# Expert phase reworked: transposed gate/up matmuls from per-slot weight copies, a shorter slot pipeline, and expert weights loaded during the attention loop

A Trainium2 kernel in raw Bass, reviewed for correctness before it was run.

## The reference

~~~python
import numpy as np
import jax
import jax.numpy as jnp
def _softmax(x, axis=-1):
    return jax.nn.softmax(x, axis=axis)
def _gelu(x):
    return jax.nn.gelu(x, approximate=True)
def _silu(x):
    return jax.nn.silu(x)
def _sigmoid(x):
    return jax.nn.sigmoid(x)
def _layernorm(x, axis=-1, eps=1e-05):
    m = jnp.mean(x, axis=axis, keepdims=True)
    v = jnp.var(x, axis=axis, keepdims=True)
    return (x - m) / jnp.sqrt(v + eps)
def _scatter_add(tgt, idx, src, axis=0):
    return tgt.at[idx].add(src)
def _segment_sum(src, seg, n):
    return jax.ops.segment_sum(src, seg, n)
kernel_name = 'mk_prb_d1_jaxref_r8_53a8ca'
def setup_inputs(seed: int=0):
    np.random.seed(seed)
    _w = jnp.asarray
    def _L0_attn_setup():
        import math
        import jax, jax.numpy as jnp
        import numpy as np
        B, T, C, H = (1, 512, 128, 16)
        HD = C // H
        def get_slopes(n):
            def pow2(n):
                start = 2 ** (-2 ** (-(math.log2(n) - 3)))
                return [start * start ** i for i in range(n)]
            if math.log2(n).is_integer():
                return pow2(n)
            cp2 = 2 ** math.floor(math.log2(n))
            return pow2(cp2) + get_slopes(2 * cp2)[0::2][:n - cp2]
        key = jax.random.key(seed)
        ks = jax.random.split(key, 5)
        x = jax.random.normal(ks[0], (B, T, C), dtype=jnp.float32)
        mk = lambda k: 0.02 * jax.random.normal(k, (C, C), dtype=jnp.float32)
        return {'x': x, 'Wq': mk(ks[1]), 'bq': jnp.zeros((C,), jnp.float32), 'Wk': mk(ks[2]), 'bk': jnp.zeros((C,), jnp.float32), 'Wv': mk(ks[3]), 'bv': jnp.zeros((C,), jnp.float32), 'Wo': 0.02 / math.sqrt(24) * jax.random.normal(ks[4], (C, C), dtype=jnp.float32), 'bo': jnp.zeros((C,), jnp.float32)}
    _L0_attn_in = _L0_attn_setup()
    def _L0_ffn_setup():
        import jax, jax.numpy as jnp
        import numpy as np
        D_MODEL = 128
        HIDDEN = 512
        NUM_EXPERTS = 8
        TOP_K = 2
        DEPTH = 12
        DEPTH_SCALE = 1.0 / np.sqrt(DEPTH)
        key = jax.random.key(seed)
        k_x, k_r, k_g, k_u, k_d = jax.random.split(key, 5)
        s_in = 1.0 / np.sqrt(D_MODEL)
        s_hid = 1.0 / np.sqrt(HIDDEN)
        return {'x': jax.random.normal(k_x, (2, 256, D_MODEL), dtype=jnp.float32), 'Wr': jax.random.normal(k_r, (D_MODEL, NUM_EXPERTS), dtype=jnp.float32) * s_in, 'Wg': jax.random.normal(k_g, (NUM_EXPERTS, D_MODEL, HIDDEN), dtype=jnp.float32) * s_in, 'Wu': jax.random.normal(k_u, (NUM_EXPERTS, D_MODEL, HIDDEN), dtype=jnp.float32) * s_in, 'Wd': jax.random.normal(k_d, (NUM_EXPERTS, HIDDEN, D_MODEL), dtype=jnp.float32) * s_hid}
    _L0_ffn_in = _L0_ffn_setup()
    _d = {'L0_attn_x': _L0_attn_in['x'], 'L0_attn_Wq': _L0_attn_in['Wq'], 'L0_attn_bq': _L0_attn_in['bq'], 'L0_attn_Wk': _L0_attn_in['Wk'], 'L0_attn_bk': _L0_attn_in['bk'], 'L0_attn_Wv': _L0_attn_in['Wv'], 'L0_attn_bv': _L0_attn_in['bv'], 'L0_attn_Wo': _L0_attn_in['Wo'], 'L0_attn_bo': _L0_attn_in['bo'], 'L0_ffn_Wr': _L0_ffn_in['Wr'], 'L0_ffn_Wg': _L0_ffn_in['Wg'], 'L0_ffn_Wu': _L0_ffn_in['Wu'], 'L0_ffn_Wd': _L0_ffn_in['Wd']}
    _x0 = _d['L0_attn_x']
    _d['L0_attn_x'] = jax.random.normal(jax.random.fold_in(jax.random.key(seed), 1), (4, 1024, 128), dtype=_x0.dtype)
    del _x0
    return _d
def reference(L0_attn_x, L0_attn_Wq, L0_attn_bq, L0_attn_Wk, L0_attn_bk, L0_attn_Wv, L0_attn_bv, L0_attn_Wo, L0_attn_bo, L0_ffn_Wr, L0_ffn_Wg, L0_ffn_Wu, L0_ffn_Wd):
    def _L0_attn_ref(x, Wq, bq, Wk, bk, Wv, bv, Wo, bo):
        import math
        import jax, jax.numpy as jnp
        import numpy as np
        B, T, C, H = (1, 512, 128, 16)
        HD = C // H
        def get_slopes(n):
            def pow2(n):
                start = 2 ** (-2 ** (-(math.log2(n) - 3)))
                return [start * start ** i for i in range(n)]
            if math.log2(n).is_integer():
                return pow2(n)
            cp2 = 2 ** math.floor(math.log2(n))
            return pow2(cp2) + get_slopes(2 * cp2)[0::2][:n - cp2]
        b, t, c = x.shape
        proj = lambda W, bias: (x @ W + bias).reshape(b, t, H, HD).transpose(0, 2, 1, 3)
        q, k, v = (proj(Wq, bq), proj(Wk, bk), proj(Wv, bv))
        scale = 1.0 / jnp.sqrt(jnp.asarray(HD, x.dtype))
        attn = jnp.einsum('bhqd,bhkd->bhqk', q, k) * scale
        slopes = jnp.asarray(get_slopes(H), dtype=x.dtype)
        alibi = -slopes[:, None, None] * (t - 1 - jnp.arange(t, dtype=x.dtype))[None, None, :]
        attn = attn + alibi
        causal = jnp.tril(jnp.ones((t, t), dtype=bool))[None, None]
        attn = jnp.where(causal, attn, jnp.finfo(x.dtype).min)
        p = jax.nn.softmax(attn, axis=-1)
        out = jnp.einsum('bhqk,bhkd->bhqd', p, v).transpose(0, 2, 1, 3).reshape(b, t, c)
        return out @ Wo + bo
    def _L0_ffn_ref(x, Wr, Wg, Wu, Wd):
        import jax, jax.numpy as jnp
        import numpy as np
        D_MODEL = 128
        HIDDEN = 512
        NUM_EXPERTS = 8
        TOP_K = 2
        DEPTH = 12
        DEPTH_SCALE = 1.0 / np.sqrt(DEPTH)
        B, T, C = x.shape
        flat_x = x.reshape(-1, C)
        logits = flat_x @ Wr
        top_vals, top_idx = jax.lax.top_k(logits, TOP_K)
        rw = jax.nn.softmax(top_vals.astype(jnp.float32), axis=-1).astype(x.dtype)
        combine = jnp.sum(rw[..., None] * jax.nn.one_hot(top_idx, NUM_EXPERTS, dtype=x.dtype), axis=1)
        g = jnp.einsum('nc,ech->neh', flat_x, Wg)
        u = jnp.einsum('nc,ech->neh', flat_x, Wu)
        h = jax.nn.silu(g) * u
        eo = jnp.einsum('neh,ehc->nec', h, Wd) * DEPTH_SCALE
        out = jnp.einsum('ne,nec->nc', combine, eo)
        return out.reshape(B, T, C)
    x = L0_attn_x
    xn = _layernorm(x, axis=-1)
    x = x + _L0_attn_ref(xn, L0_attn_Wq, L0_attn_bq, L0_attn_Wk, L0_attn_bk, L0_attn_Wv, L0_attn_bv, L0_attn_Wo, L0_attn_bo) + _L0_ffn_ref(xn, L0_ffn_Wr, L0_ffn_Wg, L0_ffn_Wu, L0_ffn_Wd)
    return x
_drawn_inputs = setup_inputs
def setup_inputs(seed=0):
    import zlib
    import numpy as np
    out = dict(_drawn_inputs(seed))
    spreads = {'L0_attn_bq': (0.0, 0.8),
     'L0_attn_bk': (0.0, 0.8),
     'L0_attn_bv': (0.0, 0.8),
     'L0_attn_bo': (0.0, 0.1)}
    factors = {'L0_attn_Wq': 8.0, 'L0_attn_Wk': 8.0, 'L0_attn_Wv': 8.0, 'L0_attn_Wo': 8.0}
    for name, (base, spread) in spreads.items():
        noise = np.random.default_rng([zlib.crc32(name.encode()), seed]).standard_normal(out[name].shape)
        drawn = base * np.exp(spread * noise) if base else spread * noise
        out[name] = jnp.asarray(drawn.astype(out[name].dtype))
    for name, factor in factors.items():
        out[name] = (out[name] * factor).astype(out[name].dtype)
    return out
~~~

## The kernel before

This version passed the check below.

Parts that the change does not touch are left out, as marked.

~~~python
import numpy as np
import concourse.bass as bass
from concourse import mybir
from contextlib import ExitStack
fp32 = mybir.dt.float32
bf16 = mybir.dt.bfloat16
i32 = mybir.dt.int32
u32 = mybir.dt.uint32
u16 = mybir.dt.uint16
ALU = mybir.AluOpType
ACT = mybir.ActivationFunctionType
AX = mybir.AxisListType
P = 128
B, T, C = 4, 1024, 128
H, HD = 16, 8
N = B * T
NT = N // P
BT = T // P
HG = 4
NHG = H // HG
G = B * NHG
HALF = T // 2
QT = HALF // P
PARTS = 3
SPLIT = PARTS * PARTS * HD
ROW_ONE = SPLIT
ROW_ZERO = ROW_ONE + PARTS
ROW_MAX = 99
ROWS = ROW_MAX + PARTS
STEP = 5
STEPS = (P - 1) // STEP
ROWS_DIAG = ROWS + STEPS
E, TOPK, HID = 8, 2, 512
HC = HID // P
SLOT_TILES = N * TOPK // P + E
ROW = C + 2
PAD = 8
NEG = -3.0e38
EPS = 1e-5
DEPTH_SCALE = 1.0 / np.sqrt(12)
UNITS = 12
SEQ0 = UNITS * HG + 1
SEQ = UNITS * HG + 2
# ... lines 44 to 77 left out
def constants(nc):
# ... lines 79 to 83 left out
    alibi = np.tile(parts, (B, 1, 1, 1))
# ... lines 85 to 100 left out
def build(nc, x, Wq, bq, Wk, bk, Wv, bv, Wo, bo, Wr, Wg, Wu, Wd, out):
    alibi, eye, causal, before, fixed_q, fixed_k = [t.ap() for t in constants(nc)]
    q_split = nc.dram_tensor("q_split", [G, HG, (2 * PARTS - 1) * HD, T], bf16).ap()
    k_split = nc.dram_tensor("k_split", [G, HG, PARTS * HD, T], bf16).ap()
    slots = nc.dram_tensor("slots", [SLOT_TILES * P, ROW], fp32).ap()
    routed = nc.dram_tensor("routed", [N * TOPK + PAD * P, C], fp32).ap()
    ctx = ExitStack()
    with ctx:
        def sb(name, shape, dt=fp32):
            return ctx.enter_context(nc.sbuf_tensor(name, shape, dt))
        def sem(name):
            return ctx.enter_context(nc.semaphore(name))
        def sems(name, n=2):
            return [sem(f"{name}{i}") for i in range(n)]
        ps = ctx.enter_context(nc.psum_tensor("ps", [P, 8, HALF], fp32))
# ... lines 116 to 125 left out
        full = [weights[:, 5 * T:6 * T], weights[:, 6 * T:7 * T]]
        rest = [weights[:, 7 * T:8 * T], weights[:, 8 * T:9 * T]]
        prob_sb = sb("prob_sb", [P, 2 * HG * HALF])
        prob = [prob_sb[:, i * HG * HALF:(i + 1) * HG * HALF].rearrange("p (c t) -> p c t", c=HG) for i in range(2)]
        split = [a.bitcast(bf16).rearrange("p (s i t) -> p s i t", s=2, i=PARTS)
                 for a in (weights[:, 9 * T:12 * T], prob_sb[:, 0:3 * T])]
        qs = [sb(f"qs{i}", [ROWS_DIAG, 2, HG, HALF], bf16) for i in range(2)]
        ks = [sb(f"ks{i}", [ROWS_DIAG, 2, HG, HALF], bf16) for i in range(2)]
# ... lines 134 to 136 left out
        junk = [sb(f"junk{i}", [P, HALF], bf16) for i in range(2)]
        ident = sb("ident", [P, P])
        before_sb = sb("before_sb", [P, P], bf16)
        ones_bf = sb("ones_bf", [P, P], bf16)
# ... lines 141 to 154 left out
        rt = [sb(f"rt{i}", [P, NT * E]) for i in range(6)]
        mask_bf = sb("mask_bf", [P, NT * E], bf16)
        rs = sb("rs", [P, 5, NT])
        ex = sb("ex", [P, 6, E])
        exi = sb("exi", [P, 2, E], i32)
        eidx = sb("eidx", [P, NT * E])
        meta = sb("meta", [P, NT, TOPK, 3])
        tile_no = sb("tile_no", [1, SLOT_TILES])
        owner = sb("owner", [1, SLOT_TILES * E])
        owner_f = sb("owner_f", [1, SLOT_TILES])
        owner_i = sb("owner_i", [1, SLOT_TILES], i32)
        stage = [sb(f"stage{i}", [P, ROW]) for i in range(2)]
        stage_idx = [sb(f"stage_idx{i}", [P, 1], u32) for i in range(2)]
        padrow = sb("padrow", [P, PAD, ROW])
        row_in = [sb(f"row_in{i}", [P, ROW]) for i in range(4)]
        row_t = [sb(f"row_t{i}", [P, P]) for i in range(2)]
        gate = [sb(f"gate{i}", [P, HID]) for i in range(2)]
        hid = [sb(f"hid{i}", [P, HID]) for i in range(2)]
        hid_t = [sb(f"hid_t{i}", [P, HID]) for i in range(2)]
        y_out = [sb(f"y_out{i}", [P, C]) for i in range(2)]
        y_idx = [sb(f"y_idx{i}", [P, 1], u32) for i in range(4)]
        heads = ot
        at_sb = hid
        xres = gate
        xbo = hid_t
        yres = [prob_sb[:, i * 2 * HALF:(i + 1) * 2 * HALF] for i in range(2)]
        fin = [prob_sb[:, (4 + i) * HALF:(5 + i) * HALF] for i in range(2)]
        s_const, s_bias, s_fixed, s_ones, s_pad, s_padded, s_iota = [sem("s_" + n) for n in (
            "const", "bias", "fixed", "ones", "pad", "padded", "iota")]
        s_x, s_rest, s_part2, s_part3, s_split = [sems("s_" + n) for n in ("x", "rest", "part2", "part3", "split")]
        s_xc, s_sq, s_var, s_std, s_ln, s_xn, s_xt_ps, s_xt, s_qk_ps, s_qk, s_v_ps, s_v, s_lg_ps, s_lg = [
            sem("s_" + n) for n in ("xc", "sq", "var", "std", "ln", "xn", "xt_ps", "xt", "qk_ps", "qk", "v_ps", "v",
                                    "lg_ps", "lg")]
        s_rt, s_gap, s_gap_exp, s_mask, s_count, s_meta, s_owner, s_weights = [sem("s_" + n) for n in (
            "rt", "gap", "gap_exp", "mask", "count", "meta", "owner", "weights")]
        s_load = [sems(f"s_load{i}_") for i in range(2)]
        s_chunk = sem("s_chunk")
        s_read = sem("s_read")
        s_mx = sem("s_mx")
        s_mpart = sem("s_mpart")
        s_mt = sem("s_mt")
        s_mrow = sems("s_mrow")
        s_score = sem("s_score")
        s_exp = sem("s_exp")
        s_causal = sem("s_causal")
        s_vcopy = sem("s_vcopy")
        s_pv = sem("s_pv")
        s_ocopy = sem("s_ocopy")
        s_ot = sem("s_ot")
        s_rden = sem("s_rden")
        s_norm = sem("s_norm")
        s_staged = sem("s_staged")
        s_scatter = sems("s_scatter")
        s_heads, s_at_ps, s_at, s_wo, s_xbo, s_res = [sem("s_" + n) for n in ("heads", "at_ps", "at", "wo", "xbo", "res")]
        s_xres = sems("s_xres")
        s_row = sems("s_row", 4)
        s_row_ps, s_row_t, s_gate_ps, s_up_ps, s_gate, s_hid, s_hid_ps, s_hid_t, s_y_ps, s_y, s_yidx = [
            sem("s_" + n) for n in ("row_ps", "row_t", "gate_ps", "up_ps", "gate", "hid", "hid_ps", "hid_t", "y_ps",
                                    "y", "yidx")]
        s_routed = sems("s_routed")
        s_yres = sems("s_yres")
        s_acc, s_fin = sem("s_acc"), sem("s_fin")
        s_out = sems("s_out")
        block = ctx.enter_context(nc.Block())
        CONST = 12 * 16
        GROUP_LOAD = 7 * 16
        def wait_apart(eng, waited, count):
            eng.wait_ge(waited, count.v())
            if count.i is not None:
                eng.nop(nofuse=True)
        def loop_of_groups(eng, step, last):
            with eng.Fori(0, last // 2) as i:
                for k in range(2):
                    step(Count(1 + k, i, 2))
        def loop_of_slots(eng, step):
            for s in range(4):
                step(Count(s))
            with eng.Fori(0, SLOT_TILES // 4 - 2) as i:
                for k in range(4):
                    step(Count(4 + k, i, 4))
            for s in range(SLOT_TILES - 4, SLOT_TILES):
                step(Count(s))
        def turn0(g):
            return g * SEQ + SEQ0
# ... lines 239 to 242 left out
        def _(sp):
            for b in range(2):
                sp.dma_start(xb[b].rearrange("p (j c) -> p j c", c=C),
                             x[b].rearrange("(j p) c -> p j c", p=P)).then_inc(s_x[b], 16)
            for dst, src in ((ident[:, :], eye), (wq_sb[:, :], Wq), (wk_sb[:, :], Wk), (wv_sb[:, :], Wv),
                             (wo_sb[:, :], Wo), (wr_sb[:, :], Wr), (before_sb[:, :].bitcast(u16), before),
                             (causal_sb[:, :], causal),
# ... lines 250 to 258 left out
            sp.wait_ge(s_pad, 2)
            for i in range(SLOT_TILES // PAD):
                sp.dma_start(slots[i * PAD * P:(i + 1) * PAD * P, :].rearrange("(j p) c -> p j c", p=P),
                             padrow[:, :, :]).then_inc(s_padded, 16)
# ... lines 263 to 268 left out
            for b in range(B):
                if b + 2 < B:
                    next_tokens(b + 2)
                for s, dst in enumerate((q_split, k_split)):
                    sp.wait_ge(s_part3[s], b + 1)
                    mine = dst[b * NHG:(b + 1) * NHG].rearrange("g h r t -> (g h) r t")
# ... lines 275 to 279 left out
            def load(g, hf):
                par = g % 2
                gi = g.v()
                lo = hf * HALF
                done = s_load[par][hf]
                for i in range(PARTS):
                    rows = slice(i * PARTS * HD, (i + 1) * PARTS * HD)
                    sp.dma_start(qs[par][rows, hf, :, :],
                                 q_split[bass.ds(gi, 1), :, i * HD:(i + PARTS) * HD, lo:lo + HALF]
                                 .rearrange("g h r t -> r (g h) t")).then_inc(done, 16)
                    sp.dma_start(ks[par][rows, hf, :, :],
                                 k_split[bass.ds(gi, 1), :, :, lo:lo + HALF]
                                 .rearrange("g h r t -> r (g h) t")).then_inc(done, 16)
                sp.dma_start(ks[par][ROW_ONE:ROW_ZERO, hf, :, :].bitcast(u16),
                             alibi[bass.ds(gi, 1), :, :, lo:lo + HALF]
                             .rearrange("g i h t -> i (g h) t")).then_inc(done, 16)
            def place_maxima(g, hf):
                sp.wait_ge(s_mt, (g * 2 + (hf + 1)).v())
                for i in range(PARTS):
                    dst = qs[g % 2][ROW_MAX + i:ROW_MAX + i + 1, hf, :, :].rearrange("p h t -> p (h t)")
                    sp.dma_start(dst.rearrange("p (m t) -> p m t", t=P), mt[hf][:, i, :]).then_inc(s_mrow[hf], 16)
            sp.wait_ge(s_fixed, 4 * 16)
            for g in range(2):
                for hf in range(2):
                    load(Count(g), hf)
            place_maxima(Count(0), 0)
            def step(g, loads=True, maxima=True):
                place_maxima(g, 1)
                if maxima:
                    place_maxima(g + 1, 0)
                if loads:
                    sp.wait_ge(s_score, (g * 24 + 16).v())
                    load(g + 2, 0)
                    sp.wait_ge(s_score, (g * 24 + 24).v())
                    load(g + 2, 1)
            step(Count(0))
            loop_of_groups(sp, step, G - 4)
            sp.wait_ge(s_lg_ps, B)
            for e in range(E):
                sp.dma_start(wg_sb[:, e * HID:(e + 1) * HID], Wg[e]).then_inc(s_weights, 16)
                sp.dma_start(wu_sb[:, e * HID:(e + 1) * HID], Wu[e]).then_inc(s_weights, 16)
                sp.dma_start(wd_sb[:, e * HID:(e + 1) * HID].rearrange("p (j c) -> p j c", c=C),
                             Wd[e].rearrange("(j p) c -> p j c", p=P)).then_inc(s_weights, 16)
            step(Count(G - 3))
            step(Count(G - 2), loads=False)
            step(Count(G - 1), loads=False, maxima=False)
            for n in range(NT // QT):
                if n >= 2:
                    sp.wait_ge(s_xbo, n - 1)
                b, hf = divmod(n, 2)
                sp.dma_start(xres[n % 2][:, :].rearrange("p (j c) -> p j c", c=C),
                             x[b, hf * HALF:(hf + 1) * HALF].rearrange("(j p) c -> p j c", p=P)
                             ).then_inc(s_xres[n % 2], 16)
            sp.wait_ge(s_padded, 16 * (SLOT_TILES // PAD))
            for r in range(TOPK):
                sp.wait_ge(s_scatter[r], 16 * NT)
            def rows(s):
                if s.a or s.c >= 4:
                    sp.wait_ge(s_y, (s + -3).v())
                    sp.wait_ge(s_yidx, (s + -3).v())
                at = s.v() * P if s.a == 0 else s.i * (s.a * P) + s.c * P
                sp.dma_start(row_in[s % 4][:, :], slots[bass.ds(at, P), :]).then_inc(s_row[s % 4], 16)
            for s in range(4):
                rows(Count(s))
            with sp.Fori(1, SLOT_TILES // 4) as i:
                for k in range(4):
                    rows(Count(k, i, 4))
            for r in range(TOPK):
                sp.wait_ge(s_routed[r], 16 * (SLOT_TILES // 2))
            for n in range(NT // QT):
                if n >= 2:
# ... lines 351 to 355 left out
        def _(pool):
            nc.gpsimd.memset(padrow[:, :, :], 0.0).then_inc(s_pad, 1)
            pool.wait_ge(s_pad, 1)
            nc.gpsimd.iota(padrow[:, :, C + 1], pattern=[[P, PAD]], base=N * TOPK, channel_multiplier=1,
                           allow_small_or_imprecise_dtypes=True).then_inc(s_pad, 1)
            nc.gpsimd.memset(ones_bf[:, :], 1.0).then_inc(s_ones, 1)
            for i in range(2):
# ... lines 363 to 366 left out
            nc.gpsimd.iota(eidx[:, :], pattern=[[0, NT], [1, E]], base=0, channel_multiplier=0,
                           allow_small_or_imprecise_dtypes=True).then_inc(s_iota, 1)
            nc.gpsimd.iota(tile_no[:, :], pattern=[[1, SLOT_TILES]], base=0, channel_multiplier=0,
                           allow_small_or_imprecise_dtypes=True).then_inc(s_iota, 1)
            nc.gpsimd.iota(meta[:, :, :, 1], pattern=[[TOPK * P, NT], [1, TOPK]], base=0, channel_multiplier=TOPK,
                           allow_small_or_imprecise_dtypes=True).then_inc(s_iota, 1)
            for b in range(B):
                parts = split[b % 2][:, 1]
# ... lines 375 to 390 left out
            pool.wait_ge(s_meta, 1)
            pool.wait_ge(s_padded, 16 * (SLOT_TILES // PAD))
            def scatter(g, k, r):
                n = g * 2 + k
                gi = g.v()
                if g.a or n.c >= 1:
                    wait_apart(pool, s_scatter[r], n * 16)
                nc.gpsimd.tensor_copy(stage[r][:, 0:C], xn[:, bass.ds(gi * (2 * C) + k * C, C)]).then_inc(s_staged, 1)
                mine = meta[:, bass.ds(gi * 2 + k, 1), r, :].rearrange("p a m -> p (a m)")
                nc.gpsimd.tensor_copy(stage[r][:, C:ROW], mine[:, 0:2]).then_inc(s_staged, 1)
                nc.gpsimd.tensor_copy(stage_idx[r][:, :], mine[:, 2:3]).then_inc(s_staged, 1)
                wait_apart(pool, s_staged, n * 6 + (3 * r + 3))
                pool.indirect_dma_start(slots[:, :], bass.IndirectOffsetOnAxis(ap=stage_idx[r][:, :], axis=0),
                                        stage[r][:, :], None).then_inc(s_scatter[r], 16)
            def step(g, values=True):
                if values:
                    if g.a or g.c:
# ... lines 408 to 431 left out
            def put(s):
                pool.wait_ge(s_yidx, (s + 1).v())
                wait_apart(pool, s_y, s + 1)
                pool.indirect_dma_start(routed[:, :], bass.IndirectOffsetOnAxis(ap=y_idx[s % 4][:, :], axis=0),
                                        y_out[s % 2][:, :], None).then_inc(s_routed[s % 2], 16)
            loop_of_slots(pool, put)
        @block.scalar
        def _(act):
# ... lines 440 to 473 left out
            def take_out(g, hf):
                act.wait_ge(s_pv, (g * UNITS + (4 if hf == 0 else UNITS)).v())
                nc.scalar.copy(ot[hf][:, :], ps[:, 6 + hf, :]).then_inc(s_ocopy, 1)
            def step(g):
                for u in range(UNITS):
                    q0 = prob_unit(u)[2]
                    n = HALF - q0
                    if g.a or g.c or u >= 2:
                        act.wait_ge(s_pv, (g * UNITS + (u - 1)).v())
                    for pair in range(2):
                        act.wait_ge(s_score, (g * 24 + (2 * u + pair + 1)).v())
                        nc.scalar.activation(prob[u % 2][:, 2 * pair:2 * pair + 2, 0:n],
                                             ps[:, 2 * pair:2 * pair + 2, 0:n], ACT.Exp).then_inc(s_exp, 1)
                    if u == 0 and (g.a or g.c):
                        take_out(g + -1, 1)
                    if u == 4:
                        take_out(g, 0)
            step(Count(0))
            loop_of_groups(act, step, G - 2)
            step(Count(G - 1))
            take_out(Count(G - 1), 1)
            for n in range(NT // QT):
# ... lines 496 to 499 left out
            def copy_row(s):
                act.wait_ge(s_row_ps, (s + 1).v())
                nc.scalar.copy(row_t[s % 2][:, :], ps[:, 4 + s % 2, 0:P]).then_inc(s_row_t, 1)
            def silu(s):
                act.wait_ge(s_gate_ps, (s + 1).v())
                if s.a or s.c >= 2:
                    act.wait_ge(s_hid, (s + -1).v())
                nc.scalar.activation(gate[s % 2][:, :], ps[:, s % 2, :], ACT.Silu).then_inc(s_gate, 1)
            def weigh(s):
                act.wait_ge(s_y_ps, (s + 1).v())
                if s.a or s.c >= 2:
                    act.wait_ge(s_routed[s % 2], (s // 2 * 16).v())
                nc.scalar.activation(y_out[s % 2][:, :], ps[:, 4 + s % 2, P:2 * P], ACT.Copy,
                                     scale=row_in[s % 4][:, C:C + 1]).then_inc(s_y, 1)
            act.wait_ge(s_res, NT // QT)
            copy_row(Count(0))
            silu(Count(0))
            copy_row(Count(1))
            def expert(s):
                peeled = not s.a
                if not peeled or s.c + 1 < SLOT_TILES:
                    silu(s + 1)
                if not peeled or s.c >= 1:
                    weigh(s + -1)
                if not peeled or s.c + 2 < SLOT_TILES:
                    copy_row(s + 2)
            loop_of_slots(act, expert)
            weigh(Count(SLOT_TILES - 1))
            for n in range(NT // QT):
                act.wait_ge(s_fin, n + 1)
                b, hf = divmod(n, 2)
                act.dma_start(out[b, hf * HALF:(hf + 1) * HALF].rearrange("(j p) c -> p j c", p=P),
                              fin[n % 2].rearrange("p (j c) -> p j c", c=C)).then_inc(s_out[n % 2], 16)
            for i in range(2):
                act.wait_ge(s_out[i], 16 * (NT // QT // 2))
        @block.vector
        def _(dve):
            chain = [0]
            def link(ins):
                chain[0] += 1
                ins.then_inc(s_ln, 1)
                dve.wait_ge(s_ln, chain[0])
            inv, var, std, r, t = [stat[:, i, :] for i in range(5)]
            def col(a):
                return a.unsqueeze(2).to_broadcast([P, BT, C])
            def tiles(a):
# ... lines 546 to 571 left out
            def values(b):
                dve.wait_ge(s_v_ps, b + 1)
                dst = vall[:, b * T:(b + 1) * T].rearrange("p (g j c) -> p j g c", g=NHG, j=BT)
                for i in range(2):
                    for j in range(4):
                        last = nc.vector.tensor_tensor(
                            dst[:, 4 * i + j],
                            ps[:, 6 + i, j * P:(j + 1) * P].rearrange("p (g c) -> p g c", g=NHG),
                            bv_row[:, :].rearrange("p (g c) -> p g c", g=NHG), ALU.add)
                    last.then_inc(s_v, 1)
                dve.wait_ge(s_lg_ps, b + 1)
                nc.vector.tensor_copy(logits[:, b * BT * E:(b + 1) * BT * E], ps[:, 0, 0:BT * E]).then_inc(s_lg, 1)
# ... lines 584 to 638 left out
            for k, pick in enumerate((pick1, pick2)):
                link(nc.vector.tensor_tensor(work, pick, pos, ALU.mult))
                last = nc.vector.tensor_reduce(meta[:, :, k, 2], work, AX.X, ALU.add)
                if k == 0:
                    link(last)
            last.then_inc(s_meta, 1)
            own = owner[:, :].rearrange("p (n e) -> p n e", e=E)
            link(nc.vector.tensor_tensor(own, ex[0:1, 2, :].unsqueeze(1).to_broadcast([1, SLOT_TILES, E]),
                                         tile_no[:, :].unsqueeze(2).to_broadcast([1, SLOT_TILES, E]), ALU.is_le))
            link(nc.vector.tensor_reduce(owner_f[:, :], own, AX.X, ALU.add))
            nc.vector.tensor_scalar(owner_i[:, :], owner_f[:, :], float(E - 1), None, ALU.min).then_inc(s_owner, 1)
            def read_chunk(g, turn, u, h):
                qt, kh, n, diagonal = max_unit(u)
# ... lines 652 to 697 left out
            split_maxima(Count(0), 0, Count(UNITS * HG))
            def step(g, ahead=True):
                turn = turn0(g)
                for u in range(UNITS):
# ... lines 702 to 704 left out
                    if u == 0:
                        split_maxima(g, 1, turn + (MT1_TURN if ahead else 0))
                    if u == 2 and (g.a or g.c):
                        divide(g + -1, 1)
                    if u == 4 and ahead:
# ... lines 710 to 712 left out
                if ahead:
                    join_maxima(g + 1, turn + SEQ)
            step(Count(0))
            loop_of_groups(dve, step, G - 2)
            step(Count(G - 1), ahead=False)
            divide(Count(G - 1), 1)
            for r in range(TOPK):
                dve.wait_ge(s_scatter[r], 16 * NT)
            dve.wait_ge(s_norm, 2 * G)
            def gather_heads(n):
                b, hf = divmod(n, 2)
                if n >= 2:
                    dve.wait_ge(s_at_ps, n - 1)
                src = attn[:, b * T:(b + 1) * T].rearrange("p (g j c) -> p j g c", g=NHG, j=BT)
                dst = heads[n % 2][:, :].rearrange("p (j g c) -> p j g c", j=QT, g=NHG)
                nc.vector.tensor_copy(dst, src[:, hf * QT:(hf + 1) * QT]).then_inc(s_heads, 1)
            gather_heads(0)
            for n in range(NT // QT):
                if n + 1 < NT // QT:
                    gather_heads(n + 1)
                dve.wait_ge(s_wo, n + 1)
                dve.wait_ge(s_xbo, n + 1)
                nc.vector.tensor_tensor(xn[:, n * HALF:(n + 1) * HALF], ps[:, 2 + n % 2, :], xbo[n % 2][:, :],
                                        ALU.add).then_inc(s_res, 1)
            def multiply(s):
                dve.wait_ge(s_gate, (s + 1).v())
                dve.wait_ge(s_up_ps, (s + 1).v())
                if s.a or s.c >= 2:
                    dve.wait_ge(s_hid_ps, (s + -1).v())
                nc.vector.tensor_tensor(hid[s % 2][:, :], ps[:, 2 + s % 2, :], gate[s % 2][:, :],
                                        ALU.mult).then_inc(s_hid, 1)
            def expert(s):
                peeled = not s.a
                if not peeled or s.c + 1 < SLOT_TILES:
                    multiply(s + 1)
                dve.wait_ge(s_hid_ps, (s + 1).v())
                if not peeled or s.c >= 2:
                    dve.wait_ge(s_y_ps, (s + -1).v())
                nc.vector.tensor_copy(hid_t[s % 2][:, :], ps[:, 6 + s % 2, :]).then_inc(s_hid_t, 1)
                dve.wait_ge(s_row[s % 4], (s // 4 * 16 + 16).v())
                if not peeled or s.c >= 4:
                    dve.wait_ge(s_routed[s % 2], (s // 2 * 16 + -16).v())
                nc.vector.tensor_copy(y_idx[s % 4][:, :], row_in[s % 4][:, C + 1:C + 2]).then_inc(s_yidx, 1)
            multiply(Count(0))
            loop_of_slots(dve, expert)
            for n in range(NT // QT):
                dve.wait_ge(s_yres[n % 2], 16 * (n // 2 + 1))
                y = yres[n % 2].rearrange("p (j r c) -> p j r c", r=TOPK, c=C)
                mine = tiles(xn[:, n * HALF:(n + 1) * HALF])
                nc.vector.tensor_tensor(mine, mine, y[:, :, 0, :], ALU.add).then_inc(s_acc, 1)
                dve.wait_ge(s_acc, n + 1)
                if n >= 2:
                    dve.wait_ge(s_out[n % 2], 16 * (n // 2))
                nc.vector.tensor_tensor(tiles(fin[n % 2]), mine, y[:, :, 1, :], ALU.add).then_inc(s_fin, 1)
        @block.tensor
        def _(pe):
            pe.wait_ge(s_const, CONST)
            for b in range(B):
                pe.wait_ge(s_xn, b + 1)
                if b:
                    pe.wait_ge(s_xt, 2 * b)
                    pe.wait_ge(s_lg, b)
                for j in range(BT):
                    last = nc.tensor.transpose(ps[:, j // 4, (j % 4) * P:(j % 4 + 1) * P],
                                               xn[:, b * T + j * C:b * T + (j + 1) * C], ident[:, :])
                    if j % 4 == 3:
                        last.then_inc(s_xt_ps, 1)
                pe.wait_ge(s_xt, 2 * b + 2)
                for s, w in enumerate((wq_sb, wk_sb)):
                    if b:
                        pe.wait_ge(s_qk, 4 * (b - 1) + 2 * s + 2)
                    for i in range(2):
                        last = nc.tensor.matmul(ps[:, 2 + 2 * s + i, :], w[:, :],
                                                xt[b % 2][:, i * HALF:(i + 1) * HALF], start=True, stop=True)
                    last.then_inc(s_qk_ps, 1)
                if b:
                    pe.wait_ge(s_v, 2 * b)
                for j in range(BT):
                    last = nc.tensor.matmul(ps[:, 6 + j // 4, (j % 4) * P:(j % 4 + 1) * P],
                                            xt[b % 2][:, j * P:(j + 1) * P], wv_sb[:, :], start=True, stop=True)
                last.then_inc(s_v_ps, 1)
                for j in range(BT):
                    last = nc.tensor.matmul(ps[:, 0, j * E:(j + 1) * E], xt[b % 2][:, j * P:(j + 1) * P],
                                            wr_sb[:, :], start=True, stop=True)
                last.then_inc(s_lg_ps, 1)
            pe.wait_ge(s_mask, 1)
            pe.wait_ge(s_ones, 1)
            nc.tensor.matmul(ps[:, 0, 0:NT * E], before_sb[:, :], mask_bf[:, :], start=True, stop=True)
            nc.tensor.matmul(ps[:, 1, 0:NT * E], ones_bf[:, :], mask_bf[:, :], start=True, stop=True
                             ).then_inc(s_count, 1)
            def chunk(g, turn, u, h):
# ... lines 804 to 806 left out
                nc.tensor.matmul(ps[:, 4 + turn % 2, 0:n],
                                 qs[g % 2][0:ROW_MAX, qt // QT, h, (qt % QT) * P:(qt % QT + 1) * P],
                                 ks[g % 2][0:ROW_MAX, kh, h, 0:n], start=True, stop=True).then_inc(s_chunk, 1)
            def wait_stacks(g, u):
                if u in (0, 4):
                    pe.wait_ge(s_load[g % 2][u // 4], (g // 2 * GROUP_LOAD + GROUP_LOAD).v())
            def transpose_maxima(src, turn):
                pe.wait_ge(s_read, (turn + -1).v())
                nc.tensor.transpose(ps[0:HG * QT, 4 + turn % 2, 0:P], src, ident[:, :]).then_inc(s_chunk, 1)
            def scores(g, u, pair):
                hf, kt, q0, diagonal = prob_unit(u)
# ... lines 818 to 822 left out
                for h in (2 * pair, 2 * pair + 1):
                    for rows, lo, hi in pieces:
                        if lo < hi:
                            last = nc.tensor.matmul(ps[:, h, lo - q0:hi - q0],
                                                    ks[g % 2][0:rows, kt // QT, h, (kt % QT) * P:(kt % QT + 1) * P],
                                                    qs[g % 2][0:rows, hf, h, lo:hi], start=True, stop=True)
                last.then_inc(s_score, 1)
            def products(g, u, piece):
                hf, kt, q0, diagonal = prob_unit(u)
# ... lines 832 to 849 left out
                if hi == HALF:
                    last.then_inc(s_pv, 1)
            def transpose_result(g, hf):
                pe.wait_ge(s_ocopy, (g * 2 + (hf + 1)).v())
                for j in range(QT):
                    last = nc.tensor.transpose(ps[:, 6 + hf, j * P:(j + 1) * P], ot[hf][:, j * P:(j + 1) * P],
                                               ident[:, :])
                last.then_inc(s_ot, 1)
            pe.wait_ge(s_ones, 5)
            pe.wait_ge(s_fixed, 4 * 16)
# ... lines 860 to 866 left out
            for pair in range(2):
                scores(Count(0), 0, pair)
            def step(g, ahead=True):
                turn = turn0(g)
                for u in range(UNITS):
# ... lines 872 to 884 left out
                    if u == 0:
                        pe.wait_ge(s_mx, (g + 1).v())
                        transpose_maxima(mx_all[:, :], turn + (MT1_TURN if ahead else 0))
                    if u == 2 and (g.a or g.c):
                        transpose_result(g + -1, 1)
                    if u == 4 and ahead:
                        pe.wait_ge(s_read, (turn + (chunk_turn(3, HG - 1) + 1)).v())
                        transpose_maxima(mx[:, 0, :], turn + MT0_TURN)
                    if u == 6:
                        transpose_result(g, 0)
            step(Count(0))
            loop_of_groups(pe, step, G - 2)
            step(Count(G - 1), ahead=False)
            transpose_result(Count(G - 1), 1)
            for n in range(NT // QT):
# ... lines 900 to 904 left out
                for j in range(QT):
                    last = nc.tensor.transpose(ps[:, n % 2, j * P:(j + 1) * P], heads[n % 2][:, j * P:(j + 1) * P],
                                               ident[:, :])
                last.then_inc(s_at_ps, 1)
                pe.wait_ge(s_at, n + 1)
                if n >= 2:
                    pe.wait_ge(s_res, n - 1)
                for j in range(QT):
                    last = nc.tensor.matmul(ps[:, 2 + n % 2, j * P:(j + 1) * P],
                                            at_sb[n % 2][:, j * P:(j + 1) * P], wo_sb[:, :], start=True, stop=True)
                last.then_inc(s_wo, 1)
            pe.wait_ge(s_owner, 1)
            pe.wait_ge(s_weights, 3 * E * 16)
            pe.wait_ge(s_res, NT // QT)
            def expert_of(s):
                return pe.value_load(owner_i[0:1, bass.ds(s.v(), 1)], min_val=0, max_val=E - 1)
            def transpose_row(s):
                pe.wait_ge(s_row[s % 4], (s // 4 * 16 + 16).v())
                if s.a or s.c >= 2:
                    pe.wait_ge(s_row_t, (s + -1).v())
                nc.tensor.transpose(ps[:, 4 + s % 2, 0:P], row_in[s % 4][:, 0:C], ident[:, :]).then_inc(s_row_ps, 1)
            def gate_up(s):
                e = expert_of(s)
                pe.wait_ge(s_row_t, (s + 1).v())
                if s.a or s.c >= 2:
                    pe.wait_ge(s_hid, (s + -1).v())
                nc.tensor.matmul(ps[:, s % 2, :], row_t[s % 2][:, :], wg_sb[:, bass.ds(e * HID, HID)],
                                 start=True, stop=True).then_inc(s_gate_ps, 1)
                nc.tensor.matmul(ps[:, 2 + s % 2, :], row_t[s % 2][:, :], wu_sb[:, bass.ds(e * HID, HID)],
                                 start=True, stop=True).then_inc(s_up_ps, 1)
            def transpose_hidden(s):
                pe.wait_ge(s_hid, (s + 1).v())
                if s.a or s.c >= 2:
                    pe.wait_ge(s_hid_t, (s + -1).v())
                for j in range(HC):
                    last = nc.tensor.transpose(ps[:, 6 + s % 2, j * P:(j + 1) * P],
                                               hid[s % 2][:, j * P:(j + 1) * P], ident[:, :])
                last.then_inc(s_hid_ps, 1)
            def down(s):
                e = expert_of(s)
                pe.wait_ge(s_hid_t, (s + 1).v())
                if s.a or s.c >= 2:
                    pe.wait_ge(s_y, (s + -1).v())
                for j in range(HC):
                    last = nc.tensor.matmul(ps[:, 4 + s % 2, P:2 * P], hid_t[s % 2][:, j * P:(j + 1) * P],
                                            wd_sb[:, bass.ds(e * HID + j * C, C)], start=(j == 0), stop=(j == HC - 1))
                last.then_inc(s_y_ps, 1)
            transpose_row(Count(0))
            gate_up(Count(0))
            transpose_row(Count(1))
            def expert(s):
                peeled = not s.a
                if not peeled or s.c + 1 < SLOT_TILES:
                    gate_up(s + 1)
                transpose_hidden(s)
                if not peeled or s.c >= 1:
                    down(s + -1)
                if not peeled or s.c + 2 < SLOT_TILES:
                    transpose_row(s + 2)
            loop_of_slots(pe, expert)
            down(Count(SLOT_TILES - 1))
_INS = ['L0_attn_x', 'L0_attn_Wq', 'L0_attn_bq', 'L0_attn_Wk', 'L0_attn_bk', 'L0_attn_Wv', 'L0_attn_bv',
        'L0_attn_Wo', 'L0_attn_bo', 'L0_ffn_Wr', 'L0_ffn_Wg', 'L0_ffn_Wu', 'L0_ffn_Wd']
def kernel(**inputs):
    import numpy as _np
    import concourse.bacc as _bacc
    from concourse import mybir as _mybir
    from concourse.bass_utils import run_bass_kernel_spmd as _run
    nc = _bacc.Bacc("TRN2", target_bir_lowering=False, num_devices=1)
    arrays, args = {}, []
    for name in _INS:
        a = _np.ascontiguousarray(inputs[name])
        arrays[f"in_{name}"] = a
        args.append(nc.dram_tensor(f"in_{name}", a.shape, _mybir.dt.from_np(a.dtype), kind="ExternalInput").ap())
    out = nc.dram_tensor("out_0", (B, T, C), _mybir.dt.float32, kind="ExternalOutput").ap()
    build(nc, *args, out)
    r = _run(nc, [arrays], core_ids=[0])
    return r.results[0]["out_0"]
~~~

## The change

The gate and up projections now use the expert's weights as the stationary operand and the transposed rows as the moving one, so the hidden activations come out already transposed and the PE transposes and `hid_t` copies disappear. Because the expert is known only at run time, VectorE copies its gate and up weights into a double buffer `wgu` two slots ahead, which gives the matmuls static stationary addresses. With one stage fewer, `down(s)` and `weigh(s)` run in slot `s` instead of one slot later. The expert weights are fetched one expert per attention group, in groups 1 to 8, which spreads that DMA traffic.

~~~diff
--- before.py
+++ after.py
@@ -169,15 +169,15 @@
         row_in = [sb(f"row_in{i}", [P, ROW]) for i in range(4)]
         row_t = [sb(f"row_t{i}", [P, P]) for i in range(2)]
         gate = [sb(f"gate{i}", [P, HID]) for i in range(2)]
         hid = [sb(f"hid{i}", [P, HID]) for i in range(2)]
-        hid_t = [sb(f"hid_t{i}", [P, HID]) for i in range(2)]
+        wgu = [sb(f"wgu{i}", [P, 2 * HID]) for i in range(2)]
         y_out = [sb(f"y_out{i}", [P, C]) for i in range(2)]
         y_idx = [sb(f"y_idx{i}", [P, 1], u32) for i in range(4)]
         heads = ot
         at_sb = hid
         xres = gate
-        xbo = hid_t
+        xbo = [w[:, 0:HID] for w in wgu]
         yres = [prob_sb[:, i * 2 * HALF:(i + 1) * 2 * HALF] for i in range(2)]
         fin = [prob_sb[:, (4 + i) * HALF:(5 + i) * HALF] for i in range(2)]
         s_const, s_bias, s_fixed, s_ones, s_pad, s_padded, s_iota = [sem("s_" + n) for n in (
             "const", "bias", "fixed", "ones", "pad", "padded", "iota")]
@@ -207,11 +207,10 @@
         s_scatter = sems("s_scatter")
         s_heads, s_at_ps, s_at, s_wo, s_xbo, s_res = [sem("s_" + n) for n in ("heads", "at_ps", "at", "wo", "xbo", "res")]
         s_xres = sems("s_xres")
         s_row = sems("s_row", 4)
-        s_row_ps, s_row_t, s_gate_ps, s_up_ps, s_gate, s_hid, s_hid_ps, s_hid_t, s_y_ps, s_y, s_yidx = [
-            sem("s_" + n) for n in ("row_ps", "row_t", "gate_ps", "up_ps", "gate", "hid", "hid_ps", "hid_t", "y_ps",
-                                    "y", "yidx")]
+        s_row_ps, s_row_t, s_wgu, s_gate_ps, s_up_ps, s_gate, s_hid, s_y_ps, s_y, s_yidx = [
+            sem("s_" + n) for n in ("row_ps", "row_t", "wgu", "gate_ps", "up_ps", "gate", "hid", "y_ps", "y", "yidx")]
         s_routed = sems("s_routed")
         s_yres = sems("s_yres")
         s_acc, s_fin = sem("s_acc"), sem("s_fin")
         s_out = sems("s_out")
@@ -302,25 +301,36 @@
             for g in range(2):
                 for hf in range(2):
                     load(Count(g), hf)
             place_maxima(Count(0), 0)
-            def step(g, loads=True, maxima=True):
+            def expert_weights(g):
+                e = (g + -1).v()
+                at = e * HID
+                sp.dma_start(wg_sb[:, bass.ds(at, HID)],
+                             Wg[bass.ds(e, 1)].rearrange("e c h -> c (e h)")).then_inc(s_weights, 16)
+                sp.dma_start(wu_sb[:, bass.ds(at, HID)],
+                             Wu[bass.ds(e, 1)].rearrange("e c h -> c (e h)")).then_inc(s_weights, 16)
+                sp.dma_start(wd_sb[:, bass.ds(at, HID)].rearrange("p (j c) -> p j c", c=C),
+                             Wd[bass.ds(e, 1)].rearrange("e (j p) c -> p (e j) c", p=P)).then_inc(s_weights, 16)
+            def step(g, loads=True, maxima=True, weights=False):
                 place_maxima(g, 1)
                 if maxima:
                     place_maxima(g + 1, 0)
+                if weights:
+                    expert_weights(g)
                 if loads:
                     sp.wait_ge(s_score, (g * 24 + 16).v())
                     load(g + 2, 0)
                     sp.wait_ge(s_score, (g * 24 + 24).v())
                     load(g + 2, 1)
             step(Count(0))
-            loop_of_groups(sp, step, G - 4)
             sp.wait_ge(s_lg_ps, B)
-            for e in range(E):
-                sp.dma_start(wg_sb[:, e * HID:(e + 1) * HID], Wg[e]).then_inc(s_weights, 16)
-                sp.dma_start(wu_sb[:, e * HID:(e + 1) * HID], Wu[e]).then_inc(s_weights, 16)
-                sp.dma_start(wd_sb[:, e * HID:(e + 1) * HID].rearrange("p (j c) -> p j c", c=C),
-                             Wd[e].rearrange("(j p) c -> p j c", p=P)).then_inc(s_weights, 16)
+            with sp.Fori(0, E // 2) as i:
+                for k in range(2):
+                    step(Count(1 + k, i, 2), weights=True)
+            with sp.Fori(E // 2, (G - 4) // 2) as i:
+                for k in range(2):
+                    step(Count(1 + k, i, 2))
             step(Count(G - 3))
             step(Count(G - 2), loads=False)
             step(Count(G - 1), loads=False, maxima=False)
             for n in range(NT // QT):
@@ -518,14 +528,12 @@
             def expert(s):
                 peeled = not s.a
                 if not peeled or s.c + 1 < SLOT_TILES:
                     silu(s + 1)
-                if not peeled or s.c >= 1:
-                    weigh(s + -1)
                 if not peeled or s.c + 2 < SLOT_TILES:
                     copy_row(s + 2)
+                weigh(s)
             loop_of_slots(act, expert)
-            weigh(Count(SLOT_TILES - 1))
             for n in range(NT // QT):
                 act.wait_ge(s_fin, n + 1)
                 b, hf = divmod(n, 2)
                 act.dma_start(out[b, hf * HALF:(hf + 1) * HALF].rearrange("(j p) c -> p j c", p=P),
@@ -733,28 +741,35 @@
                 dve.wait_ge(s_wo, n + 1)
                 dve.wait_ge(s_xbo, n + 1)
                 nc.vector.tensor_tensor(xn[:, n * HALF:(n + 1) * HALF], ps[:, 2 + n % 2, :], xbo[n % 2][:, :],
                                         ALU.add).then_inc(s_res, 1)
+            def copy_weights(s):
+                if s.a or s.c >= 2:
+                    dve.wait_ge(s_up_ps, (s + -1).v())
+                e = dve.value_load(owner_i[0:1, bass.ds(s.v(), 1)], min_val=0, max_val=E - 1)
+                both = weights[:, 0:2 * E * HID].rearrange("p (w x) -> p w x", w=2)
+                nc.vector.tensor_copy(wgu[s % 2].rearrange("p (w x) -> p w x", w=2),
+                                      both[:, :, bass.ds(e * HID, HID)]).then_inc(s_wgu, 1)
             def multiply(s):
                 dve.wait_ge(s_gate, (s + 1).v())
                 dve.wait_ge(s_up_ps, (s + 1).v())
                 if s.a or s.c >= 2:
-                    dve.wait_ge(s_hid_ps, (s + -1).v())
+                    dve.wait_ge(s_y_ps, (s + -1).v())
                 nc.vector.tensor_tensor(hid[s % 2][:, :], ps[:, 2 + s % 2, :], gate[s % 2][:, :],
                                         ALU.mult).then_inc(s_hid, 1)
             def expert(s):
                 peeled = not s.a
-                if not peeled or s.c + 1 < SLOT_TILES:
-                    multiply(s + 1)
-                dve.wait_ge(s_hid_ps, (s + 1).v())
-                if not peeled or s.c >= 2:
-                    dve.wait_ge(s_y_ps, (s + -1).v())
-                nc.vector.tensor_copy(hid_t[s % 2][:, :], ps[:, 6 + s % 2, :]).then_inc(s_hid_t, 1)
+                multiply(s)
+                if not peeled or s.c + 2 < SLOT_TILES:
+                    copy_weights(s + 2)
                 dve.wait_ge(s_row[s % 4], (s // 4 * 16 + 16).v())
                 if not peeled or s.c >= 4:
                     dve.wait_ge(s_routed[s % 2], (s // 2 * 16 + -16).v())
                 nc.vector.tensor_copy(y_idx[s % 4][:, :], row_in[s % 4][:, C + 1:C + 2]).then_inc(s_yidx, 1)
-            multiply(Count(0))
+            dve.wait_ge(s_weights, 3 * E * 16)
+            dve.wait_ge(s_owner, 1)
+            copy_weights(Count(0))
+            copy_weights(Count(1))
             loop_of_slots(dve, expert)
             for n in range(NT // QT):
                 dve.wait_ge(s_yres[n % 2], 16 * (n // 2 + 1))
                 y = yres[n % 2].rearrange("p (j r c) -> p j r c", r=TOPK, c=C)
@@ -923,31 +938,25 @@
                 if s.a or s.c >= 2:
                     pe.wait_ge(s_row_t, (s + -1).v())
                 nc.tensor.transpose(ps[:, 4 + s % 2, 0:P], row_in[s % 4][:, 0:C], ident[:, :]).then_inc(s_row_ps, 1)
             def gate_up(s):
-                e = expert_of(s)
+                pe.wait_ge(s_wgu, (s + 1).v())
                 pe.wait_ge(s_row_t, (s + 1).v())
                 if s.a or s.c >= 2:
                     pe.wait_ge(s_hid, (s + -1).v())
-                nc.tensor.matmul(ps[:, s % 2, :], row_t[s % 2][:, :], wg_sb[:, bass.ds(e * HID, HID)],
-                                 start=True, stop=True).then_inc(s_gate_ps, 1)
-                nc.tensor.matmul(ps[:, 2 + s % 2, :], row_t[s % 2][:, :], wu_sb[:, bass.ds(e * HID, HID)],
-                                 start=True, stop=True).then_inc(s_up_ps, 1)
-            def transpose_hidden(s):
-                pe.wait_ge(s_hid, (s + 1).v())
-                if s.a or s.c >= 2:
-                    pe.wait_ge(s_hid_t, (s + -1).v())
-                for j in range(HC):
-                    last = nc.tensor.transpose(ps[:, 6 + s % 2, j * P:(j + 1) * P],
-                                               hid[s % 2][:, j * P:(j + 1) * P], ident[:, :])
-                last.then_inc(s_hid_ps, 1)
+                for w, done in enumerate((s_gate_ps, s_up_ps)):
+                    for j in range(HC):
+                        at = w * HID + j * P
+                        last = nc.tensor.matmul(ps[:, 2 * w + s % 2, j * P:(j + 1) * P], wgu[s % 2][:, at:at + P],
+                                                row_t[s % 2][:, :], start=True, stop=True)
+                    last.then_inc(done, 1)
             def down(s):
                 e = expert_of(s)
-                pe.wait_ge(s_hid_t, (s + 1).v())
+                pe.wait_ge(s_hid, (s + 1).v())
                 if s.a or s.c >= 2:
                     pe.wait_ge(s_y, (s + -1).v())
                 for j in range(HC):
-                    last = nc.tensor.matmul(ps[:, 4 + s % 2, P:2 * P], hid_t[s % 2][:, j * P:(j + 1) * P],
+                    last = nc.tensor.matmul(ps[:, 4 + s % 2, P:2 * P], hid[s % 2][:, j * P:(j + 1) * P],
                                             wd_sb[:, bass.ds(e * HID + j * C, C)], start=(j == 0), stop=(j == HC - 1))
                 last.then_inc(s_y_ps, 1)
             transpose_row(Count(0))
             gate_up(Count(0))
@@ -955,15 +964,12 @@
             def expert(s):
                 peeled = not s.a
                 if not peeled or s.c + 1 < SLOT_TILES:
                     gate_up(s + 1)
-                transpose_hidden(s)
-                if not peeled or s.c >= 1:
-                    down(s + -1)
                 if not peeled or s.c + 2 < SLOT_TILES:
                     transpose_row(s + 2)
+                down(s)
             loop_of_slots(pe, expert)
-            down(Count(SLOT_TILES - 1))
 _INS = ['L0_attn_x', 'L0_attn_Wq', 'L0_attn_bq', 'L0_attn_Wk', 'L0_attn_bk', 'L0_attn_Wv', 'L0_attn_bv',
         'L0_attn_Wo', 'L0_attn_bo', 'L0_ffn_Wr', 'L0_ffn_Wg', 'L0_ffn_Wu', 'L0_ffn_Wd']
 def kernel(**inputs):
     import numpy as _np
~~~

## The check

The check is the build for the chip, then a run in the instruction-level simulator with its race detector on. The run must end, and the outputs must be finite and agree with the reference within bounds. The ways it can end:

A. it passes
B. a data race: two accesses to the same memory (SBUF, PSUM or DRAM) that nothing orders, a PSUM bank conflict among them
C. a semaphore race: a wait that different increments can meet, or an increment or clear that is not ordered with a wait and can change what the wait sees
D. deadlock or hang: instructions wait on each other for ever, whether the build finds the cycle, the simulator stops, or the run times out
E. NaN or inf turns up in an output or on the way
F. wrong values: finite, but they differ from the reference by more than the check allows
G. a read of memory that was never written or still holds another tile's data, or an access out of bounds
H. the build refuses the kernel: no space, an operand or instruction that the hardware rules do not allow, or a check of the builder such as low-precision accumulation
I. the chip stops the program with an error

## The review, before the run

**Banks 4 and 5, rows against y (least trusted).** `transpose_row(s)` writes `ps[:, 4 + s % 2, 0:P]`, `copy_row(s)` reads it on ScalarE, `down(s)` writes `ps[:, 4 + s % 2, P:2 * P]`, and `weigh(s)` reads that. Rows s and s+2 share a bank with y of slot s.

The PE order is now `gate_up(s + 1)`, `transpose_row(s + 2)`, `down(s)`. Take s=0. `transpose_row(2)` fills bank 4, columns 0:128, and raises `s_row_ps` to 3. This releases `copy_row(2)` on ScalarE. The next PE work is `down(0)`, four matmuls into bank 4, columns 128:256.

`down(0)` waits only on `s_hid >= 1`; from slot 2 on there is also `s_y >= s-1`. `multiply(0)` needs `s_gate >= 1` and `s_up_ps >= 1`. None of these follows `copy_row(2)`, so a PE write and a ScalarE read of one bank and the same partitions are unordered.

They should also overlap in time. `multiply(s)` can finish under the eight matmuls of `gate_up(s + 1)`, so `down(s)` starts straight after the transpose, when `copy_row(s + 2)` becomes ready. Disjoint columns do not help: the Trainium skill's PSUM page says any two engines on one bank and quadrant collide.

The old order avoided this. `down(s)` ran one trip later, after `gate_up(s + 2)` had waited for `s_row_t >= s+3`, which is `copy_row(s + 2)`. The opposite hazard is still closed: `transpose_row(s + 2)` follows the wait `s_row_t >= s+2`, and that copy comes after `weigh(s - 2)` on ScalarE.

**Other PSUM banks.** Gate uses banks 0/1 and up uses 2/3. `gate_up(s)` waits `s_hid >= s-1`, so `multiply(s-2)` and the `silu` before it are done. Silu reads bank `s % 2` while PE writes bank `2 + s % 2`, which is safe. The four `start=True` column slices are each complete groups, so cleared bits lose nothing.

**`wgu`.** `copy_weights(s)` waits `s_up_ps >= s-1`, so `gate_up(s-2)` has finished reading. `gate_up(s)` waits `s_wgu >= s+1`. The alias `xbo` is last read by VectorE itself, earlier in its program order.

**`hid`, `gate`, `row_t`, `row_in`, `y_idx`.** `multiply(s)` waits `s_y_ps >= s-1`, so `down(s-2)` is done. `silu(s)` waits for `multiply(s-2)`. `copy_row(s)` follows `transpose_row(s)`, which PE issues after `gate_up(s-2)`. The `s_y`, `s_yidx` and `s_routed` waits still match.

**Counts and progress.** The slot loop covers 4 + 64 + 4 = 72 slots, and the guards at 70 and 71 stop the lookahead. `s_weights` reaches 8·3·16 = 384, as both PE and VectorE wait. SP groups are 0, 1–8, 9–12, 13–15, which is all 16. Every wait points to an earlier stage, so no cycle appears.

**Weight loads.** `e = g - 1` covers 0 to 7. The loads follow `s_lg_ps >= B` and SP's `step(0)`, which waits for all 24 score increments of group 0. The staging users of `weights` shown are finished by then. The old version loaded before the last three groups, so attention does not need that region.

**Layout and numerics.** `wgu[:, at:at+P].T @ row_t` gives [hidden, token] for each 128-column chunk, exactly the stationary operand `down` needs. The arithmetic stays fp32. `both` assumes gate then up, contiguous in `weights`; those lines are hidden but the sizes fit.

**Build.** SBUF grows by 4 KiB per partition net, which looks affordable. `wgu[s % 2].rearrange` is called on the tensor rather than on a slice, and the weight DMAs use dynamic SBUF destinations. Both are small risks.

Chances: A 9%, B 79%, C 1%, D 2%, E 1%, F 1%, G 1%, H 5%, I 1%.

Forecast: B.

## The result

The version failed with a data race.

~~~text
RaceCondition: Single-core race (core 0)
WRITE(wgu0) without proper synchronization with prior op READ(wgu0) which is DVE instruction #1635, but this WRITE is only synchronized with DVE instructions through #1634.
Prior Instruction I-3041 : DVE TensorTensor wait:S[s_xbo]>=7 out=[dt.float32@xn_set+3072:[[4096, 128], [1, 512]]] in=[dt.float32@ps_set+1024:[[4096, 128], [1, 512]], dt.float32@wgu0_set:[[1024, 128], [1, 512]]] op=AluOpType.add  update:S[s_res]++1
Current Instruction I-3056 : DVE TensorCopy out=[dt.float32@wgu0_set:[[1024, 128], [1, 1024]]] in=[dt.float32@weights_set:R[DVE_tmp_3061][[12288, 128], [4096, 2], [1, 512]]]  update:S[s_wgu]++1
~~~

## The repair

A later version passed the same check. Against the failing version:

~~~diff
--- before.py
+++ after.py
@@ -513,19 +513,19 @@
             def silu(s):
                 act.wait_ge(s_gate_ps, (s + 1).v())
                 if s.a or s.c >= 2:
                     act.wait_ge(s_hid, (s + -1).v())
                 nc.scalar.activation(gate[s % 2][:, :], ps[:, s % 2, :], ACT.Silu).then_inc(s_gate, 1)
             def weigh(s):
                 act.wait_ge(s_y_ps, (s + 1).v())
                 if s.a or s.c >= 2:
                     act.wait_ge(s_routed[s % 2], (s // 2 * 16).v())
-                nc.scalar.activation(y_out[s % 2][:, :], ps[:, 4 + s % 2, P:2 * P], ACT.Copy,
+                nc.scalar.activation(y_out[s % 2][:, :], ps[:, 6 + s % 2, 0:C], ACT.Copy,
                                      scale=row_in[s % 4][:, C:C + 1]).then_inc(s_y, 1)
             act.wait_ge(s_res, NT // QT)
             copy_row(Count(0))
             silu(Count(0))
             copy_row(Count(1))
             def expert(s):
                 peeled = not s.a
                 if not peeled or s.c + 1 < SLOT_TILES:
                     silu(s + 1)
@@ -761,18 +761,19 @@
                 multiply(s)
                 if not peeled or s.c + 2 < SLOT_TILES:
                     copy_weights(s + 2)
                 dve.wait_ge(s_row[s % 4], (s // 4 * 16 + 16).v())
                 if not peeled or s.c >= 4:
                     dve.wait_ge(s_routed[s % 2], (s // 2 * 16 + -16).v())
                 nc.vector.tensor_copy(y_idx[s % 4][:, :], row_in[s % 4][:, C + 1:C + 2]).then_inc(s_yidx, 1)
             dve.wait_ge(s_weights, 3 * E * 16)
             dve.wait_ge(s_owner, 1)
+            dve.wait_ge(s_res, NT // QT)
             copy_weights(Count(0))
             copy_weights(Count(1))
             loop_of_slots(dve, expert)
             for n in range(NT // QT):
                 dve.wait_ge(s_yres[n % 2], 16 * (n // 2 + 1))
                 y = yres[n % 2].rearrange("p (j r c) -> p j r c", r=TOPK, c=C)
                 mine = tiles(xn[:, n * HALF:(n + 1) * HALF])
                 nc.vector.tensor_tensor(mine, mine, y[:, :, 0, :], ALU.add).then_inc(s_acc, 1)
                 dve.wait_ge(s_acc, n + 1)
@@ -949,19 +950,19 @@
                         last = nc.tensor.matmul(ps[:, 2 * w + s % 2, j * P:(j + 1) * P], wgu[s % 2][:, at:at + P],
                                                 row_t[s % 2][:, :], start=True, stop=True)
                     last.then_inc(done, 1)
             def down(s):
                 e = expert_of(s)
                 pe.wait_ge(s_hid, (s + 1).v())
                 if s.a or s.c >= 2:
                     pe.wait_ge(s_y, (s + -1).v())
                 for j in range(HC):
-                    last = nc.tensor.matmul(ps[:, 4 + s % 2, P:2 * P], hid[s % 2][:, j * P:(j + 1) * P],
+                    last = nc.tensor.matmul(ps[:, 6 + s % 2, 0:C], hid[s % 2][:, j * P:(j + 1) * P],
                                             wd_sb[:, bass.ds(e * HID + j * C, C)], start=(j == 0), stop=(j == HC - 1))
                 last.then_inc(s_y_ps, 1)
             transpose_row(Count(0))
             gate_up(Count(0))
             transpose_row(Count(1))
             def expert(s):
                 peeled = not s.a
                 if not peeled or s.c + 1 < SLOT_TILES:
                     gate_up(s + 1)
~~~

## Which parts matter

Each of these was run through the same check:

- only the part of the repair at lines 522 to 522 (from `nc.scalar.activation(y_out[s % 2][:, :], ps[:, 4 + s % 2, P:2 * P], AC`) of the failing version: failed with a data race, as before
- only the part of the repair at lines 770 to 770 (from `copy_weights(Count(0))`) of the failing version: failed with a data race ("PsumBankConflict: PSUM bank conflict (core 0): Activation READ(ps) and the earlier PE WRITE(ps) both use PSUM bank 4, partitions 0-31, and nothing orders them: the earlier instruction is PE instruction #3561 and engine Activation is only synchronized with PE instructions through #3557. Two engines may not access one 2048-byte PSUM bank within the same 32-partition quadrant at the same time, reads included and whether or not their bytes overlap (here partitions 0-127 on PE and 0-127 on Activation): the bank is one single-ported RAM per partition and the h")
- only the part of the repair at lines 958 to 958 (from `last = nc.tensor.matmul(ps[:, 4 + s % 2, P:2 * P], hid[s % 2][:, j * P`) of the failing version: failed with a data race, as before
- the repair without its part at lines 522 to 522 (from `nc.scalar.activation(y_out[s % 2][:, :], ps[:, 4 + s % 2, P:2 * P], AC`) of the failing version: gave wrong values ("output 0 (4, 1024, 128): relative error 9.195e-01 (under 2e-2 is asked for); farthest at (3, 386, 2): -4.385244846343994 for 1.673316240310669")
- the repair without its part at lines 770 to 770 (from `copy_weights(Count(0))`) of the failing version: failed with a data race, as before
- the repair without its part at lines 958 to 958 (from `last = nc.tensor.matmul(ps[:, 4 + s % 2, P:2 * P], hid[s % 2][:, j * P`) of the failing version: failed with a data race ("PsumBankConflict: PSUM bank conflict (core 0): Activation READ(ps) and the earlier PE WRITE(ps) both use PSUM bank 4, partitions 0-31, and nothing orders them: the earlier instruction is PE instruction #3561 and engine Activation is only synchronized with PE instructions through #3557. Two engines may not access one 2048-byte PSUM bank within the same 32-partition quadrant at the same time, reads included and whether or not their bytes overlap (here partitions 0-127 on PE and 0-127 on Activation): the bank is one single-ported RAM per partition and the h")

## Why

**The fault the tool reports.** The change makes `xbo` an alias of the new weight buffers: `xbo = [w[:, 0:HID] for w in wgu]`. It also places `copy_weights(Count(0))` and `copy_weights(Count(1))` on VectorE directly after the residual loop, ahead of the slot loop.

The prior instruction waits for `s_xbo` to reach 7 and writes `xn` at offset 3072, which is 6 · 512. It is therefore the residual add of n = 6, which reads `xbo[0]`, the first 512 columns of `wgu0`. The current instruction is a TensorCopy over all 1024 columns of `wgu0`, without a wait of its own. That is `copy_weights(Count(0))`, because the guard `if s.a or s.c >= 2` skips the `s_up_ps` wait for slots 0 and 1.

Between the two, VectorE makes these waits:
- `s_wo` and `s_xbo` for n = 7. Before its n = 7 matmuls PE waits `pe.wait_ge(s_res, n - 1)`, which is 6 and covers the adds up to n = 5 only.
- `dve.wait_ge(s_weights, 3 * E * 16)`, which SP's DMAs meet.
- `dve.wait_ge(s_owner, 1)`, which an earlier VectorE instruction meets.

None of them follows the completion of add 6. The detector does not accept program order on VectorE as ordering, so it reports a write after an unordered read. The last known instruction, #1634, would be `gather_heads(7)`, which stands just before add 6. The PE lines that would confirm this are left out. By the same code add 7 and `copy_weights(Count(1))` have the same gap on `wgu1`; no run above reports that pair.

The old version also aliased `xbo`, to `hid_t`. Its first write to `hid_t` came after `dve.wait_ge(s_hid_ps, (s + 1).v())`, and PE had waited `pe.wait_ge(s_res, NT // QT)` before any expert work. Add 6 was thus covered through another engine. The new prologue copy comes before any such wait.

**A second, independent fault.** With only the `s_res` wait added, the check fails with a PSUM conflict on bank 4: a ScalarE read against a PE write. The partial runs identify the pair. With `weigh` moved to banks 6 and 7 but `down` left in place, the same message remains, so the reader is `copy_row`. With `down` moved, the conflict is gone, so the writer is `down`.

PE issues `transpose_row(s + 2)` and then `down(s)`, both into bank `4 + s % 2`. Nothing makes `down(s)` wait for `copy_row(s + 2)`. The gap from #3557 to #3561 fits the four matmuls of `down`.

**The repair.** `dve.wait_ge(s_res, NT // QT)` makes VectorE wait until all eight of its adds have completed. It orders both `xbo` halves and cures the first fault. Without it the first race returns.

Moving y to `ps[:, 6 + s % 2, 0:C]` cures the second fault, using banks that the removed hidden transposes left free. In those banks `down(s)` still waits `s_y` for `weigh(s - 2)`. The lines in `down` and `weigh` must move together. If `down` alone moves, `weigh` reads a place where y was not written, and the output has a relative error of 9.195e-01. If `weigh` alone moves, the conflict stays.

The weight DMAs spread over the groups, the column-sliced gate and up matmuls and the layout of `wgu` are unchanged in the passing version, so none of them had to change for the check to pass.

**Not settled.** The evidence does not say whether a weaker wait, 7 before the first copy and 8 before the second, would do (not run).

## On a chip

For the reported race, harm is not shown: the Trainium skill's "VectorE: DVE Perf Modes" page measures stale data for a same-engine read after write without a semaphore, but has no measurement of a write after read such as this one. The bank conflict behind it would do harm if the two accesses met in time, because the skill's "PSUM — Partial Sum Buffer" page says that the hardware does not arbitrate, raises `PSUM_COLLISION` (status 1004), and mostly returns wrong data to the colliding reader.

## The review in hindsight

The letter was right, but the race that stopped the check first was missed. The review closed it with "The alias `xbo` is last read by VectorE itself, earlier in its program order." That took program order on one engine as ordering without looking for a wait.

The code shows the opposite convention. `link` waits on VectorE's own `s_ln` after an instruction, and `dve.wait_ge(s_acc, n + 1)` follows the add that raises it. Listing the waits between add 6 and `copy_weights(Count(0))`, namely `s_wo`, `s_xbo`, `s_weights` and `s_owner`, would have shown that none follows add 6. ScalarE and PE both wait `s_res` for `NT // QT` before the expert phase; VectorE did not.

The place the review trusted least was a real fault. The run with only the `s_res` wait fails on bank 4, and the partial runs identify the pair the review named, `down(s)` against `copy_row(s + 2)`. Its comparison with the old order, where `down(s)` came after `gate_up(s + 2)`, was also sound.

## What to carry to other kernels

When a buffer is aliased to one from an earlier phase, find the first write of the new phase and the last read of the old one, and name the semaphore wait or explicit drain that joins them, even if both run on the same engine. A prologue that fills a double buffer may skip the steady-state waits, so check what orders its first writes after the buffer's earlier uses. When a pipeline stage is moved earlier, recheck every PSUM bank that it shares with another stage: disjoint columns do not separate two engines, and the writer and reader of a moved bank must be changed together.
